# Embedding gather pacing on the GpSimd queue: completion semaphores split between the first three row tiles and the last

A Trainium2 kernel in raw Bass, reviewed for correctness before it was run.

## The reference

~~~python
import numpy as np
import jax
import jax.numpy as jnp
def _softmax(x, axis=-1):
    return jax.nn.softmax(x, axis=axis)
def _gelu(x):
    return jax.nn.gelu(x, approximate=True)
def _silu(x):
    return jax.nn.silu(x)
def _sigmoid(x):
    return jax.nn.sigmoid(x)
def _layernorm(x, axis=-1, eps=1e-05):
    m = jnp.mean(x, axis=axis, keepdims=True)
    v = jnp.var(x, axis=axis, keepdims=True)
    return (x - m) / jnp.sqrt(v + eps)
def _scatter_add(tgt, idx, src, axis=0):
    return tgt.at[idx].add(src)
def _segment_sum(src, seg, n):
    return jax.ops.segment_sum(src, seg, n)
kernel_name = 'mk_dlrm_tower_d1_rec_r8_503080'
def setup_inputs(seed: int=0):
    np.random.seed(seed)
    _w = jnp.asarray
    def _rec_inputs():
        import jax
        import jax.numpy as jnp
        _tk = jax.random.key(seed)
        dense_ctx = jax.random.normal(jax.random.fold_in(_tk, 190), (512, 16), jnp.float32)
        ids = jnp.stack([jax.random.randint(jax.random.fold_in(_tk, 200 + f), (512,), 0, v, jnp.int32) for f, v in enumerate([1000, 12500, 12500, 1000, 12500, 12500, 125000, 12500, 12500, 12500, 1000, 12500, 1250, 1000, 1250, 1250, 12500, 12500, 125000, 1000, 12500, 1250, 1000, 1000, 1250, 12500, 12500, 12500, 1000, 1000, 1250, 1000, 1250, 1000, 1000, 1000, 12500, 1250, 12500, 1000])], axis=1)
        tbl_0 = 0.05 * jax.random.normal(jax.random.fold_in(_tk, 500 + 0), (1000, 64), jnp.float32)
        tbl_1 = 0.05 * jax.random.normal(jax.random.fold_in(_tk, 500 + 1), (12500, 64), jnp.float32)
        tbl_2 = 0.05 * jax.random.normal(jax.random.fold_in(_tk, 500 + 2), (12500, 64), jnp.float32)
        tbl_3 = 0.05 * jax.random.normal(jax.random.fold_in(_tk, 500 + 3), (1000, 64), jnp.float32)
        tbl_4 = 0.05 * jax.random.normal(jax.random.fold_in(_tk, 500 + 4), (12500, 64), jnp.float32)
        tbl_5 = 0.05 * jax.random.normal(jax.random.fold_in(_tk, 500 + 5), (12500, 64), jnp.float32)
        tbl_6 = 0.05 * jax.random.normal(jax.random.fold_in(_tk, 500 + 6), (125000, 64), jnp.float32)
        tbl_7 = 0.05 * jax.random.normal(jax.random.fold_in(_tk, 500 + 7), (12500, 64), jnp.float32)
        tbl_8 = 0.05 * jax.random.normal(jax.random.fold_in(_tk, 500 + 8), (12500, 64), jnp.float32)
        tbl_9 = 0.05 * jax.random.normal(jax.random.fold_in(_tk, 500 + 9), (12500, 64), jnp.float32)
        tbl_10 = 0.05 * jax.random.normal(jax.random.fold_in(_tk, 500 + 10), (1000, 64), jnp.float32)
        tbl_11 = 0.05 * jax.random.normal(jax.random.fold_in(_tk, 500 + 11), (12500, 64), jnp.float32)
        tbl_12 = 0.05 * jax.random.normal(jax.random.fold_in(_tk, 500 + 12), (1250, 64), jnp.float32)
        tbl_13 = 0.05 * jax.random.normal(jax.random.fold_in(_tk, 500 + 13), (1000, 64), jnp.float32)
        tbl_14 = 0.05 * jax.random.normal(jax.random.fold_in(_tk, 500 + 14), (1250, 64), jnp.float32)
        tbl_15 = 0.05 * jax.random.normal(jax.random.fold_in(_tk, 500 + 15), (1250, 64), jnp.float32)
        tbl_16 = 0.05 * jax.random.normal(jax.random.fold_in(_tk, 500 + 16), (12500, 64), jnp.float32)
        tbl_17 = 0.05 * jax.random.normal(jax.random.fold_in(_tk, 500 + 17), (12500, 64), jnp.float32)
        tbl_18 = 0.05 * jax.random.normal(jax.random.fold_in(_tk, 500 + 18), (125000, 64), jnp.float32)
        tbl_19 = 0.05 * jax.random.normal(jax.random.fold_in(_tk, 500 + 19), (1000, 64), jnp.float32)
        tbl_20 = 0.05 * jax.random.normal(jax.random.fold_in(_tk, 500 + 20), (12500, 64), jnp.float32)
        tbl_21 = 0.05 * jax.random.normal(jax.random.fold_in(_tk, 500 + 21), (1250, 64), jnp.float32)
        tbl_22 = 0.05 * jax.random.normal(jax.random.fold_in(_tk, 500 + 22), (1000, 64), jnp.float32)
        tbl_23 = 0.05 * jax.random.normal(jax.random.fold_in(_tk, 500 + 23), (1000, 64), jnp.float32)
        tbl_24 = 0.05 * jax.random.normal(jax.random.fold_in(_tk, 500 + 24), (1250, 64), jnp.float32)
        tbl_25 = 0.05 * jax.random.normal(jax.random.fold_in(_tk, 500 + 25), (12500, 64), jnp.float32)
        tbl_26 = 0.05 * jax.random.normal(jax.random.fold_in(_tk, 500 + 26), (12500, 64), jnp.float32)
        tbl_27 = 0.05 * jax.random.normal(jax.random.fold_in(_tk, 500 + 27), (12500, 64), jnp.float32)
        tbl_28 = 0.05 * jax.random.normal(jax.random.fold_in(_tk, 500 + 28), (1000, 64), jnp.float32)
        tbl_29 = 0.05 * jax.random.normal(jax.random.fold_in(_tk, 500 + 29), (1000, 64), jnp.float32)
        tbl_30 = 0.05 * jax.random.normal(jax.random.fold_in(_tk, 500 + 30), (1250, 64), jnp.float32)
        tbl_31 = 0.05 * jax.random.normal(jax.random.fold_in(_tk, 500 + 31), (1000, 64), jnp.float32)
        tbl_32 = 0.05 * jax.random.normal(jax.random.fold_in(_tk, 500 + 32), (1250, 64), jnp.float32)
        tbl_33 = 0.05 * jax.random.normal(jax.random.fold_in(_tk, 500 + 33), (1000, 64), jnp.float32)
        tbl_34 = 0.05 * jax.random.normal(jax.random.fold_in(_tk, 500 + 34), (1000, 64), jnp.float32)
        tbl_35 = 0.05 * jax.random.normal(jax.random.fold_in(_tk, 500 + 35), (1000, 64), jnp.float32)
        tbl_36 = 0.05 * jax.random.normal(jax.random.fold_in(_tk, 500 + 36), (12500, 64), jnp.float32)
        tbl_37 = 0.05 * jax.random.normal(jax.random.fold_in(_tk, 500 + 37), (1250, 64), jnp.float32)
        tbl_38 = 0.05 * jax.random.normal(jax.random.fold_in(_tk, 500 + 38), (12500, 64), jnp.float32)
        tbl_39 = 0.05 * jax.random.normal(jax.random.fold_in(_tk, 500 + 39), (1000, 64), jnp.float32)
        _rk = jax.random.fold_in(_tk, 7)
        W_top1 = 0.0354441 * jax.random.normal(jax.random.fold_in(_tk, 801), (796, 512), jnp.float32)
        W_top2 = 0.0441942 * jax.random.normal(jax.random.fold_in(_tk, 802), (512, 256), jnp.float32)
        W_top3 = 0.0625 * jax.random.normal(jax.random.fold_in(_tk, 803), (256, 1), jnp.float32)
        b_top1 = jnp.zeros((512,), jnp.float32)
        b_top2 = jnp.zeros((256,), jnp.float32)
        return (dense_ctx, ids, tbl_0, tbl_1, tbl_2, tbl_3, tbl_4, tbl_5, tbl_6, tbl_7, tbl_8, tbl_9, tbl_10, tbl_11, tbl_12, tbl_13, tbl_14, tbl_15, tbl_16, tbl_17, tbl_18, tbl_19, tbl_20, tbl_21, tbl_22, tbl_23, tbl_24, tbl_25, tbl_26, tbl_27, tbl_28, tbl_29, tbl_30, tbl_31, tbl_32, tbl_33, tbl_34, tbl_35, tbl_36, tbl_37, tbl_38, tbl_39, W_top1, b_top1, W_top2, b_top2, W_top3)
    dense_ctx, ids, tbl_0, tbl_1, tbl_2, tbl_3, tbl_4, tbl_5, tbl_6, tbl_7, tbl_8, tbl_9, tbl_10, tbl_11, tbl_12, tbl_13, tbl_14, tbl_15, tbl_16, tbl_17, tbl_18, tbl_19, tbl_20, tbl_21, tbl_22, tbl_23, tbl_24, tbl_25, tbl_26, tbl_27, tbl_28, tbl_29, tbl_30, tbl_31, tbl_32, tbl_33, tbl_34, tbl_35, tbl_36, tbl_37, tbl_38, tbl_39, W_top1, b_top1, W_top2, b_top2, W_top3 = _rec_inputs()
    def _L0_rec_setup():
        import jax, jax.numpy as jnp
        import numpy as np
        def _pair_indices(num_fields):
            i_idx, j_idx = np.triu_indices(num_fields, k=1)
            return (jnp.asarray(i_idx), jnp.asarray(j_idx))
        key = jax.random.key(seed)
        k1, k2 = jax.random.split(key)
        B, F, D = (256, 40, 64)
        P = F * (F - 1) // 2
        x = jax.random.normal(k1, (B, F, D), dtype=jnp.float32)
        W = jax.random.normal(k2, (P, D, D), dtype=jnp.float32) * (1.0 / np.sqrt(D))
        return {'x': x, 'W': W}
    _L0_rec_all = _L0_rec_setup()
    _L0_rec_in = {k: v for k, v in _L0_rec_all.items() if k in ('W',)}
    del _L0_rec_all
    return {'dense_ctx': dense_ctx, 'ids': ids, 'tbl_0': tbl_0, 'tbl_1': tbl_1, 'tbl_2': tbl_2, 'tbl_3': tbl_3, 'tbl_4': tbl_4, 'tbl_5': tbl_5, 'tbl_6': tbl_6, 'tbl_7': tbl_7, 'tbl_8': tbl_8, 'tbl_9': tbl_9, 'tbl_10': tbl_10, 'tbl_11': tbl_11, 'tbl_12': tbl_12, 'tbl_13': tbl_13, 'tbl_14': tbl_14, 'tbl_15': tbl_15, 'tbl_16': tbl_16, 'tbl_17': tbl_17, 'tbl_18': tbl_18, 'tbl_19': tbl_19, 'tbl_20': tbl_20, 'tbl_21': tbl_21, 'tbl_22': tbl_22, 'tbl_23': tbl_23, 'tbl_24': tbl_24, 'tbl_25': tbl_25, 'tbl_26': tbl_26, 'tbl_27': tbl_27, 'tbl_28': tbl_28, 'tbl_29': tbl_29, 'tbl_30': tbl_30, 'tbl_31': tbl_31, 'tbl_32': tbl_32, 'tbl_33': tbl_33, 'tbl_34': tbl_34, 'tbl_35': tbl_35, 'tbl_36': tbl_36, 'tbl_37': tbl_37, 'tbl_38': tbl_38, 'tbl_39': tbl_39, 'W_top1': W_top1, 'b_top1': b_top1, 'W_top2': W_top2, 'b_top2': b_top2, 'W_top3': W_top3, 'L0_rec_W': _L0_rec_in['W']}
def reference(dense_ctx, ids, tbl_0, tbl_1, tbl_2, tbl_3, tbl_4, tbl_5, tbl_6, tbl_7, tbl_8, tbl_9, tbl_10, tbl_11, tbl_12, tbl_13, tbl_14, tbl_15, tbl_16, tbl_17, tbl_18, tbl_19, tbl_20, tbl_21, tbl_22, tbl_23, tbl_24, tbl_25, tbl_26, tbl_27, tbl_28, tbl_29, tbl_30, tbl_31, tbl_32, tbl_33, tbl_34, tbl_35, tbl_36, tbl_37, tbl_38, tbl_39, W_top1, b_top1, W_top2, b_top2, W_top3, L0_rec_W):
    import jax
    import jax.numpy as jnp
    def _L0_rec_ref(x, W):
        import jax, jax.numpy as jnp
        import numpy as np
        def _pair_indices(num_fields):
            i_idx, j_idx = np.triu_indices(num_fields, k=1)
            return (jnp.asarray(i_idx), jnp.asarray(j_idx))
        B, F, D = x.shape
        i_idx, j_idx = _pair_indices(F)
        vi = x[:, i_idx, :]
        vj = x[:, j_idx, :]
        viW = jnp.einsum('bpd,pde->bpe', vi, W)
        out = jnp.einsum('bpe,bpe->bp', viW, vj)
        return out
    e = jnp.stack([tbl_0[ids[:, 0]], tbl_1[ids[:, 1]], tbl_2[ids[:, 2]], tbl_3[ids[:, 3]], tbl_4[ids[:, 4]], tbl_5[ids[:, 5]], tbl_6[ids[:, 6]], tbl_7[ids[:, 7]], tbl_8[ids[:, 8]], tbl_9[ids[:, 9]], tbl_10[ids[:, 10]], tbl_11[ids[:, 11]], tbl_12[ids[:, 12]], tbl_13[ids[:, 13]], tbl_14[ids[:, 14]], tbl_15[ids[:, 15]], tbl_16[ids[:, 16]], tbl_17[ids[:, 17]], tbl_18[ids[:, 18]], tbl_19[ids[:, 19]], tbl_20[ids[:, 20]], tbl_21[ids[:, 21]], tbl_22[ids[:, 22]], tbl_23[ids[:, 23]], tbl_24[ids[:, 24]], tbl_25[ids[:, 25]], tbl_26[ids[:, 26]], tbl_27[ids[:, 27]], tbl_28[ids[:, 28]], tbl_29[ids[:, 29]], tbl_30[ids[:, 30]], tbl_31[ids[:, 31]], tbl_32[ids[:, 32]], tbl_33[ids[:, 33]], tbl_34[ids[:, 34]], tbl_35[ids[:, 35]], tbl_36[ids[:, 36]], tbl_37[ids[:, 37]], tbl_38[ids[:, 38]], tbl_39[ids[:, 39]]], axis=1)
    z = _L0_rec_ref(e, L0_rec_W)
    z = z.reshape(z.shape[0], -1)
    h = jnp.concatenate([z, dense_ctx], axis=1)
    h = jnp.maximum(h @ W_top1 + b_top1, 0.0)
    h = jnp.maximum(h @ W_top2 + b_top2, 0.0)
    y = h @ W_top3
    return y
_drawn_inputs = setup_inputs
def setup_inputs(seed=0):
    import zlib
    import numpy as np
    out = dict(_drawn_inputs(seed))
    spreads = {'b_top1': (0.0, 0.1), 'b_top2': (0.0, 0.1)}
    factors = {}
    for name, (base, spread) in spreads.items():
        noise = np.random.default_rng([zlib.crc32(name.encode()), seed]).standard_normal(out[name].shape)
        drawn = base * np.exp(spread * noise) if base else spread * noise
        out[name] = jnp.asarray(drawn.astype(out[name].dtype))
    for name, factor in factors.items():
        out[name] = (out[name] * factor).astype(out[name].dtype)
    return out
~~~

## The kernel before

This version passed the check below.

~~~python
from contextlib import ExitStack
import numpy as np
import concourse.bass as bass
from concourse import mybir
F32 = mybir.dt.float32
I32 = mybir.dt.int32
ALU = mybir.AluOpType
ACT = mybir.ActivationFunctionType
P = 128
B = 512
BT = B // P
F = 40
D = 64
NB = F // 2
DENSE = 16
H1, H2 = 512, 256
M1, M2 = H1 // P, H2 // P
CELLS = [("cell", i, k) for k in range(NB) for i in range(k)]
SMALL = 1000
TC = -(-SMALL // P)
SMALL_BLOCKS = [0, 2, 4]
NSM = len(SMALL_BLOCKS)
GATHERED = [k for k in range(NB) if k not in SMALL_BLOCKS]
def slots_in_order():
    slots = []
    for k in range(NB):
        slots += [("cell", i, k) for i in range(k)]
        if k % 2:
            slots.append(("diag", k // 2, k))
    return slots
SLOTS = slots_in_order()
NS = len(SLOTS)
FIRST_SLOT = [0] + [next(n for n, s in enumerate(SLOTS) if s[2] == k) for k in range(1, NB)]
W_AT = {n: at for at, n in enumerate(n for n, s in enumerate(SLOTS) if s[0] == "cell")}
PIECE = 8
NP = -(-len(W_AT) // PIECE)
PIECE_LAST = [max(n for n, at in W_AT.items() if at // PIECE == q) for q in range(NP)]
RW = 8
CHUNKS = [(n, a) for n, s in enumerate(SLOTS) for a in range(2 if s[0] == "cell" else 1)]
NCH = len(CHUNKS)
BATCH = 4
NBATCH = -(-NCH // BATCH)
BANK_BATCHES = 16
NZ = -(-NBATCH // BANK_BATCHES)
CHUNK_SLOT = [n for n, _ in CHUNKS]
LAST_CHUNK = {n: c for c, (n, _) in enumerate(CHUNKS)}
PAIR_OF_BATCHES = 2
LAG = 3
UR, PR = 3, 8
GR = 4
OHR = 7
DENSE_ROW = (NZ - 1) * P + P - DENSE
PRODS = [0]
for _s in SLOTS:
    PRODS.append(PRODS[-1] + (1 if _s[0] == "cell" else 2))
def z_row(c, half):
    batch, group = divmod(c, BATCH)
    bank, s = divmod(batch, BANK_BATCHES)
    return bank * P + 32 * group + 2 * s + half
def batch_end(b):
    return min(BATCH * b + BATCH, NCH)
def batch_slot(b):
    return CHUNK_SLOT[batch_end(b) - 1]
def batches_after(n):
    out = []
    for b in range(0, NBATCH, PAIR_OF_BATCHES):
        last = min(b + PAIR_OF_BATCHES, NBATCH) - 1
        if min(batch_slot(last) + LAG, NS - 1) == n:
            out += range(b, last + 1)
    return out
def item_slot(k):
    if k < 2:
        return 0
    return max(FIRST_SLOT[k] - 2, FIRST_SLOT[k - 1])
def look_up_slot(k):
    return max(item_slot(k) - 1, 0)
W1_AT = 12
W_FIRST = 2
def program(nc, ids, ids_small, small, row_of, w_cell, w_diag, tables, w1, w2, w3, b1, b2, dense, ident, sel, out):
    with ExitStack() as ctx:
        def sb(name, shape, dt=F32):
            return ctx.enter_context(nc.sbuf_tensor(name, shape, dt))
        def psum(name, shape):
            return ctx.enter_context(nc.psum_tensor(name, shape, F32))
        def sem(name):
            return ctx.enter_context(nc.semaphore(name))
        ids_sb = sb("ids_sb", [P, BT, F], I32)
        gath = sb("gath", [P, GR, BT, 2, D])
        xt = sb("xt", [P, NB, B])
        row_sb = sb("row_sb", [P, TC])
        w_ring = sb("w_ring", [P, RW, PIECE * P])
        wd_sb = sb("wd_sb", [P, NB // 2, D])
        prod = sb("prod", [P, PR, 2, B])
        ident_sb = sb("ident_sb", [P, P])
        sel_sb = sb("sel_sb", [P, 62])
        w3_sb = sb("w3_sb", [P, M2])
        b1_sb = sb("b1_sb", [P, M1])
        b2_sb = sb("b2_sb", [P, M2])
        late = sb("late", [P, 2 * NZ * B + M1 * H2])
        one_hot = xt[:, NB - 2 * OHR:NB, :].rearrange("p (r h) n -> p r h n", h=2)
        z_sb = late[:, 0:NZ * B].rearrange("p (t n) -> p t n", n=B)
        w1_sb = late[:, NZ * B:2 * NZ * B].rearrange("p (t n) -> p t n", n=H1)
        w2_sb = late[:, 2 * NZ * B:].rearrange("p (t n) -> p t n", n=H2)
        small_sb = late[:, 0:2 * NSM * TC * D].rearrange("p (f c d) -> p f c d", c=TC, d=D)
        ids_bc = late[:, 2 * NSM * TC * D:2 * NSM * (TC * D + B)].bitcast(I32).rearrange("p (f n) -> p f n", n=B)
        h1_sb = prod[:, 0:2, :, :].rearrange("p a c n -> p (a c) n")
        h2_sb = prod[:, 2, :, :]
        y_sb = prod[0:1, 3, 0, :]
        u = psum("u", [P, UR, 2, B])
        xp = psum("xp", [P, B])
        zp = psum("zp", [P, B])
        h1_ps = u[:, 0:2, :, :].rearrange("p a c n -> p (a c) n")
        h2_ps, y_ps = u[:, 2, :, :], xp[0:1, :]
        ids_in = sem("ids_in")
        row_in = sem("row_in")
        small_in = [sem(f"small_in{s}") for s in range(NSM)]
        small_first_in = sem("small_first_in")
        ids_bc_in = [sem(f"ids_bc_in{s}") for s in range(NSM)]
        ident_in = sem("ident_in")
        sel_in = sem("sel_in")
        diag_in = sem("diag_in")
        w_in = [sem(f"w_in{r}") for r in range(RW)]
        tower_in = sem("tower_in")
        gathered = [sem(f"gathered{r}") for r in range(GR)]
        hot_ready = sem("hot_ready")
        hot_used = sem("hot_used")
        item_done = sem("item_done")
        x_ready = sem("x_ready")
        u_filled = sem("u_filled")
        prod_ready = sem("prod_ready")
        summed = sem("summed")
        z_ready = sem("z_ready")
        h1_mm = sem("h1_mm")
        h1_act = sem("h1_act")
        h1_dve = sem("h1_dve")
        h2_mm = sem("h2_mm")
        h2_act = sem("h2_act")
        h2_dve = sem("h2_dve")
        y_mm = sem("y_mm")
        y_ready = sem("y_ready")
        stored = sem("stored")
        block = ctx.enter_context(nc.Block())
        @block.sync
        def _(sp):
            def load_small(s):
                sp.dma_start(ids_bc[:, 2 * s:2 * s + 2, :],
                             ids_small[:, 2 * s:2 * s + 2, :]).then_inc(ids_bc_in[s], 16)
                sp.dma_start(small_sb[:, 2 * s:2 * s + 2, :, :],
                             small[:, 2 * s:2 * s + 2, :, :]).then_inc(small_in[s], 16)
            def load_w(q):
                if q >= RW:
                    sp.wait_ge(u_filled, PIECE_LAST[q - RW] + 1)
                sp.dma_start(w_ring[:, q % RW, :], w_cell[q]).then_inc(w_in[q % RW], 16)
            sp.dma_start(ids_sb[:, :, :], ids).then_inc(ids_in, 16)
            sp.dma_start(ids_bc[:, 0:2, :], ids_small[:, 0:2, :]).then_inc(ids_bc_in[0], 16)
            sp.dma_start(small_sb[:, 0:2, 0:TC // 2, :], small[:, 0:2, 0:TC // 2, :]).then_inc(small_first_in, 16)
            sp.dma_start(small_sb[:, 0:2, TC // 2:TC, :], small[:, 0:2, TC // 2:TC, :]).then_inc(small_in[0], 16)
            sp.dma_start(ident_sb[:, :], ident).then_inc(ident_in, 16)
            load_small(1)
            load_w(0)
            sp.dma_start(sel_sb[:, :], sel).then_inc(sel_in, 16)
            sp.dma_start(wd_sb[:, :, :], w_diag).then_inc(diag_in, 16)
            sp.wait_ge(gathered[0], 16 * 2 * BT)
            for s in range(2, NSM):
                load_small(s)
            for q in range(1, NP):
                load_w(q)
                if q == W1_AT:
                    sp.wait_ge(item_done, SMALL_BLOCKS[-1] + 1)
                    sp.dma_start(w1_sb, w1).then_inc(tower_in, 16)
                    sp.dma_start(w2_sb, w2).then_inc(tower_in, 16)
                    sp.dma_start(w3_sb[:, :], w3).then_inc(tower_in, 16)
                    sp.dma_start(b1_sb[:, :], b1).then_inc(tower_in, 16)
                    sp.dma_start(b2_sb[:, :], b2).then_inc(tower_in, 16)
                    sp.dma_start(z_sb[P - DENSE:P, NZ - 1, :], dense).then_inc(tower_in, 16)
            sp.wait_ge(y_ready, 1)
            sp.dma_start(out, y_sb).then_inc(stored, 16)
            sp.wait_ge(stored, 16)
        @block.gpsimd
        def _(pool):
            pool.wait_ge(ids_in, 16)
            for g, k in enumerate(GATHERED):
                if g:
                    pool.wait_ge(gathered[(g - 1) % GR], 16 * 2 * BT * ((g - 1) // GR + 1))
                if g >= GR:
                    pool.wait_ge(item_done, GATHERED[g - GR] + 1)
                for half in range(2):
                    f = 2 * k + half
                    if g and half:
                        pool.wait_ge(gathered[g % GR], 16 * BT * (2 * (g // GR) + 1))
                    for t in range(BT):
                        pool.indirect_dma_start(
                            gath[:, g % GR, t, half, :], None, tables[f],
                            bass.IndirectOffsetOnAxis(ap=ids_sb[:, t, f:f + 1], axis=0),
                        ).then_inc(gathered[g % GR], 16)
        @block.scalar
        def _(act):
            act.dma_start(row_sb[:, :], row_of).then_inc(row_in, 16)
            for k in range(NB):
                act.wait_ge(item_done, k + 1)
                act.activation(xt[:, k, :], xp[:, :], ACT.Copy).then_inc(x_ready, 1)
                for t in range(NZ):
                    last = batch_slot(min(BANK_BATCHES * (t + 1), NBATCH) - 1) + LAG + 4
                    if k < NB - 1 and FIRST_SLOT[k] <= last < FIRST_SLOT[k + 1] and t < NZ - 1:
                        act.wait_ge(summed, BANK_BATCHES * (t + 1))
                        act.activation(z_sb[:, t, :], zp[:, :], ACT.Copy).then_inc(z_ready, 1)
            taken = sum(1 for t in range(NZ - 1)
                        if batch_slot(BANK_BATCHES * (t + 1) - 1) + LAG + 4 < FIRST_SLOT[NB - 1])
            for t in range(taken, NZ - 1):
                act.wait_ge(summed, BANK_BATCHES * (t + 1))
                act.activation(z_sb[:, t, :], zp[:, :], ACT.Copy).then_inc(z_ready, 1)
            act.wait_ge(summed, NBATCH)
            act.activation(z_sb[0:P - DENSE, NZ - 1, :], zp[0:P - DENSE, :], ACT.Copy).then_inc(z_ready, 1)
            act.wait_ge(tower_in, 16 * 6)
            for m in range(0, M1, 2):
                act.wait_ge(h1_mm, m + 1)
                act.activation(h1_sb[:, m, :], h1_ps[:, m, :], ACT.Relu,
                               bias=b1_sb[:, m:m + 1]).then_inc(h1_act, 1)
            act.wait_ge(h2_mm, 1)
            act.activation(h2_sb[:, 0, :], h2_ps[:, 0, :], ACT.Relu,
                           bias=b2_sb[:, 0:1]).then_inc(h2_act, 1)
            act.wait_ge(y_mm, 1)
            act.activation(y_sb, y_ps, ACT.Copy).then_inc(y_ready, 1)
        @block.tensor
        def _(pe):
            def form_item(k):
                if k:
                    pe.wait_ge(x_ready, k)
                if k in GATHERED:
                    g = GATHERED.index(k)
                    pe.wait_ge(ident_in, 16)
                    pe.wait_ge(gathered[g % GR], 16 * 2 * BT * (g // GR + 1))
                    for t in range(BT):
                        rows = gath[:, g % GR, t, :, :].rearrange("p a d -> p (a d)")
                        mm = pe.transpose(xp[:, t * P:(t + 1) * P], rows, ident_sb[:, :])
                    mm.then_inc(item_done, 1)
                    return
                s = SMALL_BLOCKS.index(k)
                if s == 0:
                    pe.wait_ge(small_first_in, 16)
                else:
                    pe.wait_ge(small_in[s], 16)
                for c in range(TC):
                    if s == 0 and c == TC // 2:
                        pe.wait_ge(small_in[0], 16)
                    pe.wait_ge(hot_ready, TC * s + c + 1)
                    for half in range(2):
                        mm = pe.matmul(xp[half * D:half * D + D, :], small_sb[:, 2 * s + half, c, :],
                                       one_hot[:, (TC * s + c) % OHR, half, :], start=c == 0, stop=c == TC - 1)
                    if c < TC - 1:
                        mm.then_inc(hot_used, 1)
                mm.then_inc(item_done, 1)
            def fill(n):
                what, i, k = SLOTS[n]
                if n >= UR:
                    pe.wait_ge(prod_ready, PRODS[n - UR + 1])
                if what == "diag":
                    pe.wait_ge(diag_in, 16)
                    pe.wait_ge(x_ready, k + 1)
                    pe.matmul(u[D:P, n % UR, 0, :], wd_sb[0:D, i, :], xt[0:D, 2 * i, :], start=True, stop=True)
                    pe.matmul(u[0:D, n % UR, 1, :], wd_sb[D:P, i, :], xt[D:P, 2 * i + 1, :],
                              start=True, stop=True).then_inc(u_filled, 1)
                    return
                q, at = divmod(W_AT[n], PIECE)
                if at == 0:
                    pe.wait_ge(w_in[q % RW], 16 * (q // RW + 1))
                if i == k - 1:
                    pe.wait_ge(x_ready, i + 1)
                for a in range(2):
                    rows = slice(a * D, a * D + D)
                    mm = pe.matmul(u[:, n % UR, a, :], w_ring[rows, q % RW, at * P:(at + 1) * P],
                                   xt[rows, i, :], start=True, stop=True)
                mm.then_inc(u_filled, 1)
            def sum_batch(b):
                bank, s = divmod(b, BANK_BATCHES)
                if s == 0 and bank > 0:
                    pe.wait_ge(z_ready, bank)
                if b == 0:
                    pe.wait_ge(sel_in, 16)
                pe.wait_ge(prod_ready, PRODS[batch_slot(b) + 1])
                for c in range(b * BATCH, batch_end(b)):
                    n, a = CHUNKS[c]
                    g = c % BATCH
                    last = s == BANK_BATCHES - 1 or c + BATCH >= NCH
                    mm = pe.matmul(zp[32 * g:32 * g + 32, :], sel_sb[:, 30 - 2 * s:62 - 2 * s],
                                   prod[:, n % PR, a, :], start=s == 0, stop=last)
                mm.then_inc(summed, 1)
            for n in range(NS):
                for k in range(NB):
                    if item_slot(k) == n:
                        form_item(k)
                fill(n)
                for b in batches_after(n):
                    sum_batch(b)
            pe.wait_ge(tower_in, 16 * 6)
            for t in range(NZ):
                pe.wait_ge(z_ready, t + 1)
                for m in range(M1):
                    mm = pe.matmul(h1_ps[:, m, :], w1_sb[:, t, m * P:(m + 1) * P], z_sb[:, t, :],
                                   start=t == 0, stop=t == NZ - 1)
                    if t == NZ - 1:
                        mm.then_inc(h1_mm, 1)
            for t in range(M1):
                if t % 2 == 0:
                    pe.wait_ge(h1_act, t // 2 + 1)
                else:
                    pe.wait_ge(h1_dve, t // 2 + 1)
                for m in range(M2):
                    mm = pe.matmul(h2_ps[:, m, :], w2_sb[:, t, m * P:(m + 1) * P], h1_sb[:, t, :],
                                   start=t == 0, stop=t == M1 - 1)
                    if t == M1 - 1:
                        mm.then_inc(h2_mm, 1)
            pe.wait_ge(h2_act, 1)
            pe.matmul(y_ps, w3_sb[:, 0:1], h2_sb[:, 0, :], start=True, stop=False)
            pe.wait_ge(h2_dve, 1)
            pe.matmul(y_ps, w3_sb[:, 1:2], h2_sb[:, 1, :], start=False, stop=True).then_inc(y_mm, 1)
        @block.vector
        def _(dve):
            def look_up(s):
                for c in range(TC):
                    h = TC * s + c
                    if h >= OHR:
                        s0, c0 = divmod(h - OHR, TC)
                        if c0 == TC - 1:
                            dve.wait_ge(item_done, SMALL_BLOCKS[s0] + 1)
                        else:
                            dve.wait_ge(hot_used, (TC - 1) * s0 + c0 + 1)
                    if c == 0:
                        dve.wait_ge(ids_bc_in[s], 16)
                    dve.tensor_scalar(one_hot[:, h % OHR, :, :], ids_bc[:, 2 * s:2 * s + 2, :], row_sb[:, c:c + 1],
                                      None, ALU.is_equal).then_inc(hot_ready, 1)
            def multiply(n):
                what, i, k = SLOTS[n]
                dve.wait_ge(u_filled, n + 1)
                if n >= PR:
                    dve.wait_ge(summed, LAST_CHUNK[n - PR] // BATCH + 1)
                if what == "diag":
                    dve.tensor_tensor(prod[D:P, n % PR, 0, :], u[D:P, n % UR, 0, :], xt[D:P, 2 * i, :],
                                      ALU.mult).then_inc(prod_ready, 1)
                    dve.tensor_tensor(prod[0:D, n % PR, 0, :], u[0:D, n % UR, 1, :], xt[0:D, 2 * i + 1, :],
                                      ALU.mult).then_inc(prod_ready, 1)
                    return
                if i == 0:
                    dve.wait_ge(x_ready, k + 1)
                x = xt[:, k, :].unsqueeze(1).broadcast_to([P, 2, B])
                dve.tensor_tensor(prod[:, n % PR, :, :], u[:, n % UR, :, :], x, ALU.mult).then_inc(prod_ready, 1)
            dve.wait_ge(row_in, 16)
            for n in range(NS):
                for s, k in enumerate(SMALL_BLOCKS):
                    if look_up_slot(k) == n:
                        look_up(s)
                multiply(n)
            dve.wait_ge(tower_in, 16 * 6)
            for m in range(1, M1, 2):
                dve.wait_ge(h1_mm, m + 1)
                dve.tensor_scalar(h1_sb[:, m, :], h1_ps[:, m, :], b1_sb[:, m:m + 1], 0.0,
                                  ALU.add, ALU.max).then_inc(h1_dve, 1)
            dve.wait_ge(h2_mm, 2)
            dve.tensor_scalar(h2_sb[:, 1, :], h2_ps[:, 1, :], b2_sb[:, 1:2], 0.0,
                              ALU.add, ALU.max).then_inc(h2_dve, 1)
def pair_number(order, i, j):
    a, b = sorted((order[i], order[j]))
    return a * F - a * (a + 1) // 2 + b - a - 1, order[i] > order[j]
def pair_weight(w, order, i, j):
    n, swapped = pair_number(order, i, j)
    return w[n].T if swapped else w[n]
def cell_weights(w, order):
    got = np.zeros((NP, P, PIECE, P), w.dtype)
    for n, at in W_AT.items():
        _, i, k = SLOTS[n]
        for a in range(2):
            for half in range(2):
                got[at // PIECE, a * D:a * D + D, at % PIECE, half * D:half * D + D] = \
                    pair_weight(w, order, 2 * i + a, 2 * k + half)
    return got.reshape(NP, P, PIECE * P)
def diag_weights(w, order):
    got = np.zeros((P, NB // 2, D), w.dtype)
    for m in range(NB // 2):
        got[:D, m] = pair_weight(w, order, 4 * m, 4 * m + 1)
        got[D:, m] = pair_weight(w, order, 4 * m + 3, 4 * m + 2)
    return got
def top_rows(w, order):
    got = np.zeros((NZ * P, w.shape[1]), w.dtype)
    for c, (n, a) in enumerate(CHUNKS):
        what, i, k = SLOTS[n]
        for half in range(2):
            if what == "cell":
                pair = 2 * i + a, 2 * k + half
            else:
                pair = (4 * i, 4 * i + 1) if half else (4 * i + 2, 4 * i + 3)
            got[z_row(c, half)] = w[pair_number(order, *pair)[0]]
    got[DENSE_ROW:DENSE_ROW + DENSE] = w[F * (F - 1) // 2:]
    return tiles(got)
def tiles(w):
    return np.ascontiguousarray(w.reshape(-1, P, w.shape[1]).transpose(1, 0, 2))
def kernel(**inputs):
    import concourse.bacc as bacc
    from concourse.bass_utils import run_bass_kernel_spmd
    x = {name: np.asarray(a) for name, a in inputs.items()}
    sel = np.zeros((P, 62), np.float32)
    sel[:D, 30] = 1
    sel[D:, 31] = 1
    small_fields = [2 * k + half for k in SMALL_BLOCKS for half in range(2)]
    sizes = [x[f"tbl_{f}"].shape[0] for f in range(F)]
    first = [f for f in range(F) if sizes[f] == SMALL][:2 * NSM]
    rest = iter([f for f in range(F) if f not in first])
    order = [first[small_fields.index(f)] if f in small_fields else next(rest) for f in range(F)]
    ids = x["ids"][:, order]
    small = np.zeros((2 * NSM, TC * P, D), np.float32)
    for n, f in enumerate(first):
        small[n, :SMALL] = x[f"tbl_{f}"]
    data = {
        "ids": np.ascontiguousarray(ids.reshape(BT, P, F).transpose(1, 0, 2)),
        "ids_small": np.ascontiguousarray(ids[:, small_fields].T),
        "small": np.ascontiguousarray(small.reshape(2 * NSM, TC, P, D).transpose(2, 0, 1, 3)),
        "row_of": np.arange(TC * P, dtype=np.float32).reshape(TC, P).T.copy(),
        "w_cell": cell_weights(x["L0_rec_W"], order),
        "w_diag": diag_weights(x["L0_rec_W"], order),
        "w_top1": top_rows(x["W_top1"], order),
        "w_top2": tiles(x["W_top2"]),
        "w_top3": np.ascontiguousarray(x["W_top3"].reshape(M2, P).T),
        "b_top1": np.ascontiguousarray(x["b_top1"].reshape(M1, P).T),
        "b_top2": np.ascontiguousarray(x["b_top2"].reshape(M2, P).T),
        "dense": np.ascontiguousarray(x["dense_ctx"].T),
        "ident": np.eye(P, dtype=np.float32),
        "sel": sel,
    }
    for f in order:
        if f not in first:
            data[f"tbl_{f}"] = x[f"tbl_{f}"]
    nc = bacc.Bacc("TRN2", target_bir_lowering=False, num_devices=1)
    arrays, aps = {}, {}
    for name, a in data.items():
        arrays[f"in_{name}"] = a
        aps[name] = nc.dram_tensor(f"in_{name}", a.shape, mybir.dt.from_np(a.dtype), kind="ExternalInput").ap()
    out = nc.dram_tensor("y", (B, 1), F32, kind="ExternalOutput").ap()
    ids_small = aps["ids_small"].unsqueeze(0).broadcast_to([P, 2 * NSM, B])
    program(nc, aps["ids"], ids_small, aps["small"], aps["row_of"],
            [aps["w_cell"][q] for q in range(NP)], aps["w_diag"], [aps.get(f"tbl_{f}") for f in order],
            aps["w_top1"], aps["w_top2"], aps["w_top3"], aps["b_top1"], aps["b_top2"], aps["dense"],
            aps["ident"], aps["sel"], out.rearrange("b o -> o b"))
    return run_bass_kernel_spmd(nc, [arrays], core_ids=[0]).results[0]["y"]
~~~

## The change

Each gathered field pair is fetched as two halves of four indirect DMAs, and the GpSimd queue used to wait for all four before issuing the next group. The change gives the fourth DMA of each half its own semaphore, `gathered_last`. GpSimd can then start the next group once the first three have landed, which overlaps the completion latency of the last one. The tensor engine waits on both semaphores before it transposes the rows, and the sync engine waits on both before it loads the third small table.

~~~diff
--- before.py
+++ after.py
@@ -121,8 +121,9 @@
         diag_in = sem("diag_in")
         w_in = [sem(f"w_in{r}") for r in range(RW)]
         tower_in = sem("tower_in")
         gathered = [sem(f"gathered{r}") for r in range(GR)]
+        gathered_last = [sem(f"gathered_last{r}") for r in range(GR)]
         hot_ready = sem("hot_ready")
         hot_used = sem("hot_used")
         item_done = sem("item_done")
         x_ready = sem("x_ready")
@@ -159,9 +160,10 @@
             load_small(1)
             load_w(0)
             sp.dma_start(sel_sb[:, :], sel).then_inc(sel_in, 16)
             sp.dma_start(wd_sb[:, :, :], w_diag).then_inc(diag_in, 16)
-            sp.wait_ge(gathered[0], 16 * 2 * BT)
+            sp.wait_ge(gathered[0], 16 * 2 * (BT - 1))
+            sp.wait_ge(gathered_last[0], 16 * 2)
             for s in range(2, NSM):
                 load_small(s)
             for q in range(1, NP):
                 load_w(q)
@@ -180,20 +182,20 @@
         def _(pool):
             pool.wait_ge(ids_in, 16)
             for g, k in enumerate(GATHERED):
                 if g:
-                    pool.wait_ge(gathered[(g - 1) % GR], 16 * 2 * BT * ((g - 1) // GR + 1))
+                    pool.wait_ge(gathered[(g - 1) % GR], 16 * 2 * (BT - 1) * ((g - 1) // GR + 1))
                 if g >= GR:
                     pool.wait_ge(item_done, GATHERED[g - GR] + 1)
                 for half in range(2):
                     f = 2 * k + half
                     if g and half:
-                        pool.wait_ge(gathered[g % GR], 16 * BT * (2 * (g // GR) + 1))
+                        pool.wait_ge(gathered[g % GR], 16 * (BT - 1) * (2 * (g // GR) + 1))
                     for t in range(BT):
                         pool.indirect_dma_start(
                             gath[:, g % GR, t, half, :], None, tables[f],
                             bass.IndirectOffsetOnAxis(ap=ids_sb[:, t, f:f + 1], axis=0),
-                        ).then_inc(gathered[g % GR], 16)
+                        ).then_inc((gathered if t < BT - 1 else gathered_last)[g % GR], 16)
         @block.scalar
         def _(act):
             act.dma_start(row_sb[:, :], row_of).then_inc(row_in, 16)
             for k in range(NB):
@@ -228,9 +230,10 @@
                     pe.wait_ge(x_ready, k)
                 if k in GATHERED:
                     g = GATHERED.index(k)
                     pe.wait_ge(ident_in, 16)
-                    pe.wait_ge(gathered[g % GR], 16 * 2 * BT * (g // GR + 1))
+                    pe.wait_ge(gathered[g % GR], 16 * 2 * (BT - 1) * (g // GR + 1))
+                    pe.wait_ge(gathered_last[g % GR], 16 * 2 * (g // GR + 1))
                     for t in range(BT):
                         rows = gath[:, g % GR, t, :, :].rearrange("p a d -> p (a d)")
                         mm = pe.transpose(xp[:, t * P:(t + 1) * P], rows, ident_sb[:, :])
                     mm.then_inc(item_done, 1)
~~~

## The check

The check is the build for the chip, then a run in the instruction-level simulator with its race detector on. The run must end, and the outputs must be finite and agree with the reference within bounds. The ways it can end:

A. it passes
B. a data race: two accesses to the same memory (SBUF, PSUM or DRAM) that nothing orders, a PSUM bank conflict among them
C. a semaphore race: a wait that different increments can meet, or an increment or clear that is not ordered with a wait and can change what the wait sees
D. deadlock or hang: instructions wait on each other for ever, whether the build finds the cycle, the simulator stops, or the run times out
E. NaN or inf turns up in an output or on the way
F. wrong values: finite, but they differ from the reference by more than the check allows
G. a read of memory that was never written or still holds another tile's data, or an access out of bounds
H. the build refuses the kernel: no space, an operand or instruction that the hardware rules do not allow, or a check of the builder such as low-precision accumulation
I. the chip stops the program with an error

## The review, before the run

The change touches only the ordering of the gathers, so the question is which edges disappeared and whether the remaining ones cover every reader and every reuse.

**Increments per ring slot.** With `BT = 4`, each half adds 3×16 = 48 to `gathered[r]` and 16 to `gathered_last[r]`. A full item therefore adds 96 and 32. The tensor engine waits for `16 * 2 * (BT - 1) * (g // GR + 1)` = 96(m+1) and `16 * 2 * (g // GR + 1)` = 32(m+1), with m = g // GR. There are 17 gathered items. The last is g = 16 on slot 0, which waits for 480 and 160, and five items supply exactly that.

**Can `gathered[r]` be met by the wrong DMAs?** The half-way wait is 48(2m+1). All earlier items on that slot were confirmed when GpSimd passed `gathered[(g - 1) % GR]` one iteration after each. Half 1 has not been issued, so only half 0's first three DMAs can complete the count. Item 0 has no half-way wait; its six DMAs are awaited together at 96.

**Can `gathered_last[r]` be met by the wrong DMAs?** This deserves the least trust, because GpSimd never waits on this semaphore. The Trainium skill's DMA page warns that two in-flight DMAs sharing a semaphore make intermediate counts meaningless. Both halves' last DMAs may be in flight together, but the only waits are at multiples of 32, which need both.

The next increments on the slot come from item g+4. GpSimd issues those only after `pool.wait_ge(item_done, GATHERED[g - GR] + 1)`. That increment comes from the last transpose, which follows the tensor engine's wait for 32(m+1). So no later DMA can fill an earlier count.

**Sync engine.** Its wait for `gathered_last[0]` at 32 is not ordered before item 4's increments. Those increments can start only after 32 was reached, so its first 32 always come from item 0. The old wait for 128 on `gathered[0]` had the same shape. The wait paces loads into separate parts of `late`; it protects no buffer reuse.

**`gath` data.** Reads: `form_item` waits on both semaphores before any of the four transposes, so tile t = 3 is covered in both halves. Reuse: item g+4 overwrites the slot only after `item_done` of item g. The write-after-write against a late t = 3 DMA of item g closes through the same chain, last DMA → tensor wait → `item_done` → GpSimd. The skill's DMA page says that queue order does not order completions; nothing here relies on it.

**Other users of the old edge.** `gathered` is waited on only by sync, GpSimd and tensor, and all four wait sites were updated. `ids_sb` is loaded once and never rewritten. The weight ring, `xp`, `u`, `prod`, `zp` and the `late` aliases keep their own unchanged semaphores.

**Deadlock.** Item 0's gathers need only `ids_in`, so sync's new wait always ends. Items 1 to 3 need only earlier gathers. Item g ≥ 4 needs the transposes of item g-4, whose DMAs are already issued. `item_done` rises in order of k, and no cycle is added.

**Outstanding descriptors.** Item 0 already had eight indirect DMAs outstanding. Semaphores alone would now permit more than eight, since last DMAs can pile up across four slots. Each moves only 128 rows, about eight data descriptors per engine, far below the descriptor scratch.

**Build.** Four more semaphores bring the total to roughly 46 of the 256 on the core, of which some are reserved. `(gathered if t < BT - 1 else gathered_last)[g % GR]` indexes lists of length `GR`. No shape, dtype or instruction changed.

**Numerics.** The arithmetic is identical to the version that passed.

Chances: A 92%, B 2%, C 3%, D 1%, E 0.3%, F 0.5%, G 0.4%, H 0.5%, I 0.3%.

Forecast: A

## The result

The version passed the check. It also gave the right result on a Trainium2 chip.

## An earlier try

An earlier version of this change failed with a semaphore race:

~~~text
SemaphoreRace: Pool (I-143) waits for semaphore $121 gathered0 >= 112, which can be met by Pool (I-119) (incremented it to 16), Pool (I-122) (incremented it to 32), Pool (I-125) (incremented it to 48), Pool (I-128) (incremented it to 64), Pool (I-131) (incremented it to 80), Pool (I-134) (incremented it to 96), Pool (I-137) (incremented it to 112) and also by Pool (I-122) (incremented it to 32), Pool (I-125) (incremented it to 48), Pool (I-128) (incremented it to 64), Pool (I-131) (incremented it to 80), Pool (I-134) (incremented it to 96), Pool (I-137) (incremented it to 112), Pool (I-140) (incremented it to 128): on hardware the wait may pass after either.
~~~

From that version to this one:

~~~diff
--- before.py
+++ after.py
@@ -122,6 +122,7 @@
         w_in = [sem(f"w_in{r}") for r in range(RW)]
         tower_in = sem("tower_in")
         gathered = [sem(f"gathered{r}") for r in range(GR)]
+        gathered_last = [sem(f"gathered_last{r}") for r in range(GR)]
         hot_ready = sem("hot_ready")
         hot_used = sem("hot_used")
         item_done = sem("item_done")
@@ -160,7 +161,8 @@
             load_w(0)
             sp.dma_start(sel_sb[:, :], sel).then_inc(sel_in, 16)
             sp.dma_start(wd_sb[:, :, :], w_diag).then_inc(diag_in, 16)
-            sp.wait_ge(gathered[0], 16 * 2 * BT)
+            sp.wait_ge(gathered[0], 16 * 2 * (BT - 1))
+            sp.wait_ge(gathered_last[0], 16 * 2)
             for s in range(2, NSM):
                 load_small(s)
             for q in range(1, NP):
@@ -181,18 +183,18 @@
             pool.wait_ge(ids_in, 16)
             for g, k in enumerate(GATHERED):
                 if g:
-                    pool.wait_ge(gathered[(g - 1) % GR], 16 * 2 * BT * ((g - 1) // GR + 1) - 16)
+                    pool.wait_ge(gathered[(g - 1) % GR], 16 * 2 * (BT - 1) * ((g - 1) // GR + 1))
                 if g >= GR:
                     pool.wait_ge(item_done, GATHERED[g - GR] + 1)
                 for half in range(2):
                     f = 2 * k + half
                     if g and half:
-                        pool.wait_ge(gathered[g % GR], 16 * BT * (2 * (g // GR) + 1) - 16)
+                        pool.wait_ge(gathered[g % GR], 16 * (BT - 1) * (2 * (g // GR) + 1))
                     for t in range(BT):
                         pool.indirect_dma_start(
                             gath[:, g % GR, t, half, :], None, tables[f],
                             bass.IndirectOffsetOnAxis(ap=ids_sb[:, t, f:f + 1], axis=0),
-                        ).then_inc(gathered[g % GR], 16)
+                        ).then_inc((gathered if t < BT - 1 else gathered_last)[g % GR], 16)
         @block.scalar
         def _(act):
             act.dma_start(row_sb[:, :], row_of).then_inc(row_in, 16)
@@ -229,7 +231,8 @@
                 if k in GATHERED:
                     g = GATHERED.index(k)
                     pe.wait_ge(ident_in, 16)
-                    pe.wait_ge(gathered[g % GR], 16 * 2 * BT * (g // GR + 1))
+                    pe.wait_ge(gathered[g % GR], 16 * 2 * (BT - 1) * (g // GR + 1))
+                    pe.wait_ge(gathered_last[g % GR], 16 * 2 * (g // GR + 1))
                     for t in range(BT):
                         rows = gath[:, g % GR, t, :, :].rearrange("p a d -> p (a d)")
                         mm = pe.transpose(xp[:, t * P:(t + 1) * P], rows, ident_sb[:, :])
~~~

## Which parts matter

Each of these was run through the same check:

- the change without its part at lines 163 to 163 (from `sp.wait_ge(gathered[0], 16 * 2 * BT)`) of the kernel before: failed with a semaphore race ("SemaphoreRace: SP (I-63) waits for semaphore $121 gathered0 >= 128, which can be met by Pool (I-119) (incremented it to 16), Pool (I-122) (incremented it to 32), Pool (I-125) (incremented it to 48), Pool (I-131) (incremented it to 64), Pool (I-134) (incremented it to 80), Pool (I-137) (incremented it to 96), Pool (I-223) (incremented it to 112), Pool (I-226) (incremented it to 128) and also by Pool (I-119) (incremented it to 16), Pool (I-122) (incremented it to 32), Pool (I-125) (incremented it to 48), Pool (I-131) (incremented it to 64), Pool (I-134) (i")
- the change without its part at lines 184 to 184 (from `pool.wait_ge(gathered[(g - 1) % GR], 16 * 2 * BT * ((g - 1) // GR + 1)`) of the kernel before: deadlocked ("DeadlockException: Deadlock detected! / simulate(): machine quiescent with 17 timeline(s) still parked — deadlock: /   core 0 I-144: parked on SemWait { wait: SyncWait { sync_type: semaphore, id: 121, ant_name: Some("gathered0"), wait_mode: sem_ge_imm, wait_value: Some(128), wait_reg: None }, receive_overhead_ns: 8 }")
- the change without its part at lines 232 to 232 (from `pe.wait_ge(gathered[g % GR], 16 * 2 * BT * (g // GR + 1))`) of the kernel before: deadlocked ("DeadlockException: Deadlock detected! / simulate(): machine quiescent with 26 timeline(s) still parked — deadlock: /   core 0 I-2072: parked on SemWait { wait: SyncWait { sync_type: semaphore, id: 130, ant_name: Some("hot_used"), wait_mode: sem_ge_imm, wait_value: Some(8), wait_reg: None }, receive_overhead_ns: 7 }")

## Why

**The Pool waits.** Item 0 has no half-way wait (`if g and half:`), so its eight gathers may all still be in flight when Pool reaches the g = 1 wait on `gathered[0]`. In this version six of the eight add to `gathered[0]`, and the wait is `16 * 2 * (BT - 1) * ((g - 1) // GR + 1)` = 96. That count needs all six, so only one set of increments can meet it.

The earlier try kept all eight on one semaphore and waited for 112. Any seven of eight gathers meet 112, and the report names two such sets, one without I-140 and one without I-119. Its half-way wait, `16 * BT * (2 * (g // GR) + 1) - 16`, has the same shape, any three of four. No report printed above names it.

Moving the exempted DMA to `gathered_last` turns a partial count into a full one. By the Trainium skill's page "DMA: Bandwidth & Descriptors", a software-generated DMA's 16 increments come from 16 engines that finish independently. On the chip, 112 would therefore not even mean seven whole gathers.

**Later trips.** At g = 5 the half-way wait is 48 × 3 = 144 on slot 1. Item 1 gave 96, which Pool confirmed at g = 2, and half 0 of item 5 gives 48. Half 1 is not issued yet, so the count is exact again.

**`gathered_last`.** Pool never waits on it. Its waits, at 32(m+1) on the tensor engine and 32 on sync, each need both halves' last DMAs. Item g+4 adds to the same slot only after `pool.wait_ge(item_done, GATHERED[g - GR] + 1)`. That increment follows the tensor engine's two waits and the four transposes. The same chain guards the reuse of `gath`, including tile t = 3.

**What the left-out parts decide.**
- Sync kept at 128 on `gathered[0]`: item 0 gives only 96. The rest comes from item 4, whose first half issues three such gathers at once, and any two of them reach 128. The check reported a semaphore race.
- Pool's item wait kept at the old count: in Pool's order, the g = 1 wait for 128 stands before the g = 4 gathers that would next raise `gathered0`. Pool waits for its own later instructions. The parked wait printed, `gathered0` at 128, fits only this line in that version.
- The tensor wait kept at the old count: `form_item(1)` wants 128 on `gathered[0]`. The missing 32 must come from item 4. Pool issues item 4 only after `item_done` reaches 2, and the tensor engine raises that after this same wait. The two hold each other.

The printed line of that last run, `hot_used` at 8, is a victim. In VectorE order, `look_up(1)` at c = 7 waits for the first chunk of block 2. In tensor order that chunk stands after block 1, where the engine is stuck. The tensor engine's own parked wait is not printed; it follows from the code.

**Not settled.** Each left-out part restores whole old lines. Dropping only `pe.wait_ge(gathered_last[g % GR], ...)` was not run; by the code nothing would then order half 1's last gather before the transpose that reads it. Dropping only sync's `gathered_last` wait was not run; by the code it guards no buffer reuse. Restoring the old half-way count was not run; by the code, g = 1 would wait for 64 where only 48 can arrive. Whether the overlap saves time is not shown.

## On a chip

This version also gave the right result on a Trainium2 chip. One right run does not cover every order in which the DMA engines may finish; that rests on the full-count waits in the code and on the skill page's rule that only a full count means the data has landed. Nothing shown tells whether the kernel became faster.

## The review in hindsight

The forecast was right. The deciding step was to count the increments per slot for each semaphore: "The tensor engine waits for `16 * 2 * (BT - 1) * (g // GR + 1)` = 96(m+1)", set against 96 and 32 given per item, followed by the test of whether another DMA could fill an earlier count. That is the property the earlier try lacked.

The review treated item 0 separately, "its six DMAs are awaited together at 96". That is the very trip on which the earlier try was reported.

It also noted that "all four wait sites were updated". The left-out runs show that the update was needed at three of them: sync's old count gave a semaphore race, and the old Pool item count and the old tensor count gave deadlocks.

The chain it drew for reuse, "last DMA → tensor wait → `item_done` → GpSimd", holds in the code. No real flaw shows; the descriptor estimate was rough, and the passing run and the right result on the chip do not contradict it.

## What to carry to other kernels

When a wait is loosened so that some DMAs may still be in flight, do not subtract from the count of a shared semaphore: a count that a subset can meet does not say which DMAs have landed. If the exempted DMAs get their own semaphore, check that every reader and every reuse of their destination is still ordered after it, and that each wait's count can be met by one set of increments alone. Then recompute every wait on the old semaphore, on every engine. A stale count may deadlock, or may be met later by another trip's increments, and the parked wait that a deadlock report prints may be a victim far from the stale line.
